# A change to a kernel

A Trainium2 kernel in raw Bass. Each change is traced through the code before it is run; then its result is given, and at the end why.

## The inputs

From the reference program:

~~~python
kernel_name = 'mk_gnn_ffn_d1_gnn_r32_8a3d21'
~~~

The reference program's inputs, by name, type and shape:

~~~text
x: float32 [10000, 512]
src: int32 [10000]
dst: int32 [10000]
edge_attr_512: float32 [10000, 512]
L0_gnn_Wm: float32 [512, 512]
L0_gnn_bm: float32 [512]
L0_gnn_Wu: float32 [512, 1024]
L0_gnn_bu: float32 [512]
L0_gnn_gamma: float32 [512]
L0_gnn_beta: float32 [512]
L0_ffn_gate_w: float32 [512, 16]
L0_ffn_w1: float32 [16, 512, 64]
L0_ffn_b1: float32 [16, 64]
L0_ffn_w2: float32 [16, 64, 512]
L0_ffn_b2: float32 [16, 512]
L0_ffn_sw1: float32 [512, 64]
L0_ffn_sb1: float32 [64]
L0_ffn_sw2: float32 [64, 512]
L0_ffn_sb2: float32 [512]
~~~

## The kernel

This version passes the check below. Parts that the changes do not touch are left out, as marked.

~~~python
from contextlib import ExitStack
import concourse.bass as bass
from concourse import mybir
P = 128
ALU = mybir.AluOpType
ACT = mybir.ActivationFunctionType
F32 = mybir.dt.float32
I32 = mybir.dt.int32
BF16 = mybir.dt.bfloat16
AX_X = mybir.AxisListType.X
EPS = 1e-5
CREDIT = 2
class At:
    def __init__(self, pair, half):
        self.pair, self.half = pair, half
# ... lines 16 to 23 left out
    def within(self, count):
        return not self.static or 0 <= self.n < count
# ... lines 26 to 29 left out
    def freed(self):
        return self.n + 1
    @property
    def landed(self):
        return (self.pair + 1) * 16
    @property
    def landed_before(self):
        return self.pair * 16
def alone(eng):
    eng.nop(nofuse=True)
def for_tiles(eng, count, lead, lag, step):
    first = (lag + 1) // 2 * 2
    pairs_end = (count - lead) // 2
    for k in range(-lead, first):
        step(At(k // 2, k % 2))
    with eng.Fori(first // 2, pairs_end) as pair:
        step(At(pair, 0))
        step(At(pair, 1))
    for k in range(2 * pairs_end, count + lag):
        step(At(k // 2, k % 2))
def gnn_then_expert_choice_ffn(nc, x, src, dst, dst_c, edge_attr, WmN, bm, WuT, bu, gamma, beta,
                               gate, w1, b1, w2, b2, sw1, sb1, sw2, sb2, out):
    N, D = x.shape
    EDGES = edge_attr.shape[0]
    DC = D // P
    _, NT = src.shape
    TAIL = N - (NT - 1) * P
    assert EDGES == N and NT * P >= N
    E, _, H = w1.shape
    CAP = N // E
    SLOT_P = 125
    SLOT_G = CAP // SLOT_P
    assert SLOT_P * SLOT_G == CAP and D == DC * P
    TOK = NT * P
    CH = P // E
# ... lines 65 to 67 left out
    RL = CL // RQ
    assert RQ * RL == CL
    AW = D + 1
    TW = D + E
# ... lines 72 to 75 left out
    TRASH = N + 1
    assert TRASH + P <= AROWS
    agg = nc.dram_tensor("agg", (AROWS, AW), F32, kind="Internal").ap()
    fused_w_d = nc.dram_tensor("fused_w_d", (P, DC * D), F32, kind="Internal").ap()
# ... lines 80 to 86 stand in the diff
            return scope.enter_context(nc.sbuf_tensor(name, shape, dt))
        def sem(name):
            return whole.enter_context(nc.semaphore(name))
        def pair_of(name):
            return [sem(f"{name}0"), sem(f"{name}1")]
        bank = [whole.enter_context(nc.psum_tensor(f"bank{i}", [P, 512], F32)) for i in range(8)]
        ident = sb("ident", [P, P])
# ... lines 94 to 96 left out
        def node_slot(t):
            return nodes[:, bass.ds(t.n * D, D)]
        def rows(ap, t, last):
            return ap[(NT - 1) * P:(NT - 1) * P + TAIL, :] if last else ap[bass.ds(t.n * P, P), :]
        zeros_done, const_in, fused_stored = sem("zeros_done"), sem("const_in"), sem("fused_stored")
        p0_pool, p0_dve, p0_pe, fused_copied, parts_ready = [sem(s) for s in ("p0_pool", "p0_dve", "p0_pe", "fused_copied", "parts_ready")]
# ... lines 103 to 169 left out
        scattered = pair_of("scattered")
        p1_const = sem("p1_const")
        src_picked = sem("src_picked")
        x_raw, x_stats, x_eps, x_rstd = sem("x_raw"), sem("x_stats"), sem("x_eps"), sem("x_rstd")
        g_raw, g_stats, g_eps, g_rstd = sem("g_raw"), sem("g_stats"), sem("g_eps"), sem("g_rstd")
        x_norm, x_turned, x_turned_sb = sem("x_norm"), sem("x_turned"), sem("x_turned_sb")
        g_norm, msg_ready, same_ready, earlier = sem("g_norm"), sem("msg_ready"), sem("same_ready"), sem("earlier")
        idx_step, idx_ready = sem("idx_step"), sem("idx_ready")
        sums, sums_sb, left, left_sb = sem("sums"), sem("sums_sb"), sem("left"), sem("left_sb")
# ... lines 179 to 188 left out
        def credit(eng, *sems):
            for s in sems:
                eng.sem_inc(s, CREDIT)
        with ExitStack() as scope, nc.Block() as block:
            def two(name, shape, dt=F32):
                return [sb(f"{name}{b}", shape, dt, scope) for b in range(2)]
            wul_sb = sb("wul_sb", [P, DC, D], scope=scope)
            bu_sb = sb("bu_sb", [P, D], scope=scope)
# ... lines 197 to 199 left out
            dst_f = sb("dst_f", [P, NT], scope=scope)
            to_trash = sb("to_trash", [P, NT], scope=scope)
            trash_row = sb("trash_row", [P, 1], scope=scope)
            before = sb("before", [P, P], scope=scope)
            x_t, xg, ea = two("x_t", [P, D]), two("xg", [P, D]), two("ea", [P, D])
            dst_row = two("dst_row", [P, P], I32)
            src_idx, dst_idx = two("src_idx", [P, 1], I32), two("dst_idx", [P, 1], I32)
            xs6, gs6 = two("xs6", [P, 6]), two("gs6", [P, 6])
            xs, gs = two("xs", [P, 5]), two("gs", [P, 5])
            xn, msg, xT = two("xn", [P, D]), two("msg", [P, D]), two("xT", [P, D])
            same, prior, n_prior, moved = two("same", [P, P]), sb("prior", [P, P], scope=scope), two("n_prior", [P, 1]), two("moved", [P, 1])
            sum_sb, degree = two("sum_sb", [P, AW]), two("degree", [P, 1])
            ps_turn, ps_left, ps_sum = bank[0:2], bank[2:4], bank[4:6]
# ... lines 213 to 274 left out
            def _(act):
                credit(act, x_turned_sb, sums_sb)
                def step(k):
                    t = k + -1
                    if t.within(NT):
                        act.wait_ge(sums, t.done)
                        act.wait_ge(scattered[t.half], t.landed_before)
                        nc.scalar.copy(sum_sb[t.half][:, D:D + 1], degree[t.half][:])
                        nc.scalar.copy(sum_sb[t.half][:, 0:D], ps_sum[t.half][:]).then_inc(sums_sb, 1)
                    t = k + 1
                    if t.within(NT):
                        act.wait_ge(x_turned, t.done)
                        act.wait_ge(left, t.freed)
                        nc.scalar.copy(xT[t.half][:], ps_turn[t.half][:]).then_inc(x_turned_sb, 1)
                for_tiles(act, NT, 1, 4, step)
            @block.vector
            def _(dve):
                credit(dve, x_raw, x_stats, g_raw, g_stats, x_norm, g_norm, msg_ready, same_ready, earlier, idx_step, idx_ready, left_sb)
                dve.wait_ge(w1_in, 80)
                dve.wait_ge(p1_const, 3)
                nc.vector.tensor_copy(dst_f[:], dst_col[:]).then_inc(p1_const, 1)
                dve.wait_ge(p1_const, 4)
                nc.vector.tensor_scalar(to_trash[:], dst_f[:], -1.0, trash_row[:], ALU.mult, ALU.add).then_inc(p1_const, 1)
                nc.vector.tensor_tensor(bu_sb[:], bu_sb[:], fused_b_sb[:], ALU.add).then_inc(p1_const, 1)
                dve.wait_ge(p1_const, 6)
                def stats(t, data, arrived, six, raw, two_, stats_done, free):
                    dve.wait_ge(arrived[t.half], t.landed)
                    alone(dve)
                    nc.vector.bn_stats(six[t.half][:], data[t.half][:]).then_inc(raw, 1)
                    dve.wait_ge(raw, t.done)
                    dve.wait_ge(free, t.freed)
# ... lines 306 to 334 stand in the diff
                        dve.wait_ge(sums_sb, t.freed)
                        nc.vector.tensor_scalar(same[b][:], dst_row[b][:], dst_f[:, column], 0.0, ALU.is_equal, ALU.add,
                                                accum_out=degree[b][:]).then_inc(same_ready, 1)
                        dve.wait_ge(same_ready, t.done)
                        nc.vector.tensor_tensor_reduce(out=prior[:], in0=same[b][:], in1=before[:], scale=1.0, scalar=0.0,
                                                       op0=ALU.mult, op1=ALU.add, accum_out=n_prior[b][:]).then_inc(earlier, 1)
                        stats(t, xg, xg_in, gs6, g_raw, gs, g_stats, g_norm)
                    t2 = k + 2
                    if t2.within(NT):
                        stats(t2, x_t, x_in, xs6, x_raw, xs, x_stats, x_norm)
                    if t.within(NT):
                        dve.wait_ge(earlier, t.done)
                        nc.vector.tensor_scalar(moved[b][:], n_prior[b][:], 1.0, to_trash[:, column], ALU.min, ALU.mult).then_inc(idx_step, 1)
                for_tiles(dve, NT, 2, 4, step)
            @block.tensor
            def _(pe):
                credit(pe, x_turned, left, sums)
                pe.wait_ge(w1_in, 80)
                def step(k):
                    b = k.half
                    if k.within(NT):
                        pe.wait_ge(x_turned_sb, k.done)
                        pe.wait_ge(left_sb, k.freed)
                        for c in range(DC):
                            mm = nc.tensor.matmul(ps_left[b][:], xT[b][:, c * P:(c + 1) * P], wul_sb[:, c, :],
                                                  start=(c == 0), stop=(c == DC - 1))
                        mm.then_inc(left, 1)
                    t = k + 1
                    if t.within(NT):
                        pe.wait_ge(x_norm, t.done)
                        pe.wait_ge(x_turned_sb, t.freed)
                        for c in range(DC):
                            mm = nc.tensor.transpose(ps_turn[t.half][:, c * P:(c + 1) * P], xn[t.half][:, c * P:(c + 1) * P], ident[:])
                        mm.then_inc(x_turned, 1)
                    if k.within(NT):
                        pe.wait_ge(msg_ready, k.done)
                        pe.wait_ge(same_ready, k.done)
                        pe.wait_ge(sums_sb, k.freed)
                        nc.tensor.matmul(ps_sum[b][:], same[b][:], msg[b][:], start=True, stop=True).then_inc(sums, 1)
                for_tiles(pe, NT, 1, 0, step)
        c2_in = sem("c2_in")
        ag_in, y_in, xr_in = pair_of("ag_in"), pair_of("y_in"), pair_of("xr_in")
        table_stored, hidden_stored = pair_of("table_stored"), pair_of("hidden_stored")
        ag_turned, ag_turned_sb, upd = sem("ag_turned"), sem("ag_turned_sb"), sem("upd")
        deg_max, deg_inv, deg_turned, no_edge_ready = sem("deg_max"), sem("deg_inv"), sem("deg_turned"), sem("no_edge_ready")
        y_raw, y_stats, y_eps, y_rstd, y_bias, y_norm = [sem(f"y_{s}") for s in ("raw", "stats", "eps", "rstd", "bias", "norm")]
# ... lines 381 to 388 stand in the diff
            def two(name, shape, dt=F32):
                return [sb(f"{name}{b}", shape, dt, scope) for b in range(2)]
            fused_sb = sb("fused_sb", [P, DC, D], scope=scope)
# ... lines 392 to 417 stand in the diff
                        sp.wait_ge(deg_max, t.freed)
                        alone(sp)
                        sp.dma_start(ag[t.half][:], agg[bass.ds(t.n * P, P), :]).then_inc(ag_in[t.half], 16)
                    t = k + 3
                    if t.within(NT):
                        last = t.static and t.n == NT - 1
                        sp.wait_ge(y_norm, t.freed)
                        sp.dma_start(y_t[t.half][0:TAIL if last else P, :], rows(x, t, last)).then_inc(y_in[t.half], 16)
                    t = k
                    if t.within(NT):
                        last = t.static and t.n == NT - 1
                        sp.wait_ge(x1_ready, t.freed)
                        sp.dma_start(res[t.half][0:TAIL if last else P, :], rows(x, t, last)).then_inc(xr_in[t.half], 16)
                    t = k + -3
                    if t.within(NT):
                        sp.wait_ge(z_norm, t.done)
                        sp.dma_start(table[bass.ds(t.n * P, P), 0:D], z[t.half][:]).then_inc(table_stored[t.half], 16)
# ... lines 435 to 441 stand in the diff
                        sp.wait_ge(s[t.half], t.landed)
            @block.gpsimd
            def _(pool):
                credit(pool, y_eps, y_rstd, y_bias, o_eps, o_rstd, z_eps, z_rstd, z_bias, res_ready)
                pool.wait_ge(c2_in, 96)
                def step(k):
                    t = k + -1
                    if t.within(NT):
                        rstd_on_pool(pool, t, os_[t.half], o_stats, o_eps, o_rstd)
                    t = k + -2
                    if t.within(NT):
                        rstd_on_pool(pool, t, zs[t.half], z_stats, z_eps, z_rstd, z_bias)
                    t = k + -1
                    if t.within(NT):
                        b = t.half
                        pool.wait_ge(xr_in[b], t.landed)
                        nc.gpsimd.tensor_tensor(res[b][:], res[b][:], beta_sb[:], ALU.add).then_inc(res_ready, 1)
                    t = k + 2
                    if t.within(NT):
                        rstd_on_pool(pool, t, ys[t.half], y_stats, y_eps, y_rstd, y_bias)
                for_tiles(pool, NT, 2, 2, step)
            @block.scalar
            def _(act):
                credit(act, y_norm, u_gelu, ag_turned_sb, z_norm, z_turned_sb, hidden_sb)
                def step(k):
                    t = k + -3
                    if t.within(NT):
                        act.wait_ge(z_bias, t.done)
                        act.wait_ge(z_turned, t.freed)
                        act.wait_ge(table_stored[t.half], t.landed_before)
                        nc.scalar.activation(z[t.half][:], node_slot(t), ACT.Identity, bias=zs[t.half][:, 4:5],
                                             scale=zs[t.half][:, 3:4]).then_inc(z_norm, 1)
                    t = k + 1
                    if t.within(NT):
                        act.wait_ge(ag_turned, t.done)
                        act.wait_ge(upd, t.done - 1)
                        nc.scalar.copy(agT[:], ps_agT[:]).then_inc(ag_turned_sb, 1)
                    t = k + -1
                    if t.within(NT):
                        act.wait_ge(u_ready, t.done)
                        nc.scalar.activation(upd_sb[t.half][:], upd_sb[t.half][:], ACT.Gelu).then_inc(u_gelu, 1)
                    t = k + 1
                    if t.within(NT):
                        act.wait_ge(y_bias, t.done)
                        act.wait_ge(o_ready, t.freed)
                        nc.scalar.activation(yn[t.half][:], y_t[t.half][:], ACT.Identity, bias=ys[t.half][:, 4:5],
# ... lines 488 to 500 stand in the diff
            def _(dve):
                credit(dve, y_raw, y_stats, o_raw, o_stats, z_raw, z_stats, deg_max, deg_inv, no_edge_ready,
                       u_ready, o_ready, o_gamma, x1_ready, logit_sb)
                dve.wait_ge(c2_in, 96)
                def stats(t, data, six, raw, two_, stats_done, free):
                    alone(dve)
                    nc.vector.bn_stats(six[t.half][:], data).then_inc(raw, 1)
                    dve.wait_ge(raw, t.done)
                    dve.wait_ge(free, t.freed)
                    alone(dve)
                    nc.vector.bn_aggr(two_[t.half][:, 0:2], six[t.half][:]).then_inc(stats_done, 1)
                def step(k):
                    t = k + -1
                    if t.within(NT):
                        b = t.half
                        dve.wait_ge(upd, t.done)
                        dve.wait_ge(deg_inv, t.done)
                        dve.wait_ge(x1_ready, t.freed)
                        nc.vector.scalar_tensor_tensor(upd_sb[b][:], ps_upd[b][:], deg[b][:, 1:2], node_slot(t),
                                                       ALU.mult, ALU.add).then_inc(u_ready, 1)
                    t = k + 1
                    if t.within(NT):
                        b = t.half
                        dve.wait_ge(deg_turned, t.done)
                        dve.wait_ge(upd, t.freed)
                        nc.vector.tensor_scalar(no_edge[b][:], ps_deg[0:3, 0:P], 0.0, -1.0, ALU.is_equal, ALU.mult).then_inc(no_edge_ready, 1)
                        dve.wait_ge(u_ready, t.freed)
                        nc.vector.tensor_scalar(deg[b][:, 0:1], ag[b][:, D:D + 1], 1.0, None, ALU.max).then_inc(deg_max, 1)
                    t = k + -2
                    if t.within(NT):
                        b = t.half
                        dve.wait_ge(o_rstd, t.done)
                        nc.vector.scalar_tensor_tensor(upd_sb[b][:], upd_sb[b][:], os_[b][:, 0:1], gamma_sb[:],
                                                       ALU.subtract, ALU.mult).then_inc(o_gamma, 1)
                        dve.wait_ge(o_gamma, t.done)
                        dve.wait_ge(res_ready, t.done)
                        nc.vector.scalar_tensor_tensor(node_slot(t), upd_sb[b][:], os_[b][:, 3:4], res[b][:],
                                                       ALU.mult, ALU.add).then_inc(x1_ready, 1)
                    t = k + 1
                    if t.within(NT):
                        dve.wait_ge(deg_max, t.done)
                        nc.vector.reciprocal(deg[t.half][:, 1:2], deg[t.half][:, 0:1]).then_inc(deg_inv, 1)
                    t = k + -1
                    if t.within(NT):
                        dve.wait_ge(u_gelu, t.done)
                        dve.wait_ge(y_norm, t.done)
# ... lines 547 to 554 stand in the diff
                        stats(t, upd_sb[t.half][:], os6, o_raw, os_, o_stats, x1_ready)
                    t = k + -2
                    if t.within(NT):
                        dve.wait_ge(x1_ready, t.done)
                        stats(t, node_slot(t), zs6, z_raw, zs, z_stats, z_norm)
                    t = k + 2
                    if t.within(NT):
                        dve.wait_ge(y_in[t.half], t.landed)
                        stats(t, y_t[t.half][:], ys6, y_raw, ys, y_stats, y_norm)
# ... lines 564 to 570 stand in the diff
                    if t.within(NT):
                        b = t.half
                        pe.wait_ge(ag_in[b], t.landed)
                        pe.wait_ge(ag_turned_sb, t.done - 1)
                        for c in range(DC):
                            mm = nc.tensor.transpose(ps_agT[:, c * P:(c + 1) * P], ag[b][:, c * P:(c + 1) * P], ident[:])
                        mm.then_inc(ag_turned, 1)
                        pe.wait_ge(no_edge_ready, t.done - 1)
                        nc.tensor.transpose(ps_deg[0:3, 0:P], ag[b][:, D:D + 1].to_broadcast([P, 3]), ident[:]).then_inc(deg_turned, 1)
                    if k.within(NT):
                        b = k.half
                        pe.wait_ge(ag_turned_sb, k.done)
                        pe.wait_ge(u_ready, k.freed)
                        for c in range(DC):
                            nc.tensor.matmul(ps_upd[b][:], agT[:, c * P:(c + 1) * P], fused_sb[:, c, :],
                                             start=(c == 0), stop=False)
                        pe.wait_ge(no_edge_ready, k.done)
                        nc.tensor.matmul(ps_upd[b][:], no_edge[b][:], fused_b3[:], start=False, stop=True).then_inc(upd, 1)
                    t = k + -5
# ... lines 590 to 605 stand in the diff
                        pe.wait_ge(z_turned_sb, t.done - 1)
                        for c in range(DC):
                            mm = nc.tensor.transpose(ps_zT[:, c * P:(c + 1) * P], z[t.half][:, c * P:(c + 1) * P], ident[:])
                        mm.then_inc(z_turned, 1)
                for_tiles(pe, NT, 1, 5, step)
        BITS = 30
        TRI = 3
        NTRI = -(-NT // TRI)
        assert NT == (NTRI - 1) * TRI + 1 and NTRI < BITS
        TURN = 4
        c3_in, h_in, prob_stored = sem("c3_in"), pair_of("h_in"), sem("prob_stored")
# ... lines 617 to 624 stand in the diff
            prob = sb("prob", [P, TB, E], scope=scope)
            stat = sb("stat", [P, NT], scope=scope)
            mine = sb("mine", [P, E], scope=scope)
            same_e = sb("same_e", [P, P], scope=scope)
# ... lines 629 to 632 left out
            hits = marks[:, 0:CL]
            one = sb("one", [P, 1], scope=scope)
            cand, kth, bit, keep = [sb(n, [P, 1], I32, scope) for n in ("cand", "kth", "bit", "keep")]
            count, n_gt, need = [sb(n, [P, 1], scope=scope) for n in ("count", "n_gt", "need")]
# ... lines 637 to 644 stand in the diff
            def _(sp):
                sp.dma_start(sw2_sb[0:H, :], sw2).then_inc(c3_in, 16)
                sp.dma_start(sw2_sb[H:H + 1, :], sb2).then_inc(c3_in, 16)
                sp.dma_start(sb1_sb[:], sb1).then_inc(c3_in, 16)
# ... lines 649 to 658 stand in the diff
                            sp.dma_start(out[(NT - 1) * P:N, :], nodes[0:TAIL, (NT - 1) * D:NT * D]).then_inc(out_stored, 16)
                        else:
                            sp.wait_ge(added_pool, k.done)
                            alone(sp)
                            sp.dma_start(out[bass.ds(k.n * (TRI * P), TRI * P), :].rearrange("(a p) n -> p a n", p=P),
                                         nodes[:, bass.ds(k.n * (TRI * D), TRI * D)].rearrange("p (a n) -> p a n", a=TRI)).then_inc(out_stored, 16)
                for_tiles(sp, NTRI, 2, 0, step)
                sp.wait_ge(fin_dve, 14)
                for c in range(CH):
                    sp.dma_start(rank_d[:, c * RQ:(c + 1) * RQ, :].rearrange("e q l -> e (q l)"),
                                 marks[c * E:(c + 1) * E, :]).then_inc(rank_stored, 16)
                sp.wait_ge(out_stored, 16 * NTRI)
                sp.wait_ge(rank_stored, 16 * CH)
            @block.gpsimd
            def _(pool):
                credit(pool, added_pool)
# ... lines 675 to 678 left out
                nc.gpsimd.affine_select(out=prob[:, NT - 1, :], in_=prob[:, NT - 1, :], compare_op=ALU.is_ge, fill=-1.0,
                                        base=TAIL - 1, pattern=[[0, E]], channel_multiplier=-1).then_inc(p3_pool, 1)
                pool.wait_ge(p3_pool, 2)
                pool.dma_start(table.rearrange("(t p) w -> p t w", p=P)[:, :, D:TW], prob[:, 0:NT, :]).then_inc(prob_stored, 16)
                def step(k):
                    if k.within(NTRI - 1):
                        rest = nodes[:, bass.ds(k.n * (TRI * D) + D, (TRI - 1) * D)]
                        pool.wait_ge(copied, k.done)
                        nc.gpsimd.tensor_tensor(rest, rest, tmp[k.half][:], ALU.add).then_inc(added_pool, 1)
                for_tiles(pool, NTRI - 1, 0, 0, step)
                pool.wait_ge(prob_stored, 16)
            @block.scalar
            def _(act):
                credit(act, h_gelu, copied)
                act.wait_ge(p3_dve, 4)
                nc.scalar.activation(prob[:, 0:NT, :], lg[:, 0:NT, :], ACT.Exp).then_inc(p3_act, 1)
                act.wait_ge(c3_in, 48)
                act.wait_ge(p3_pool, 2)
                nc.scalar.copy(ties[:].rearrange("p (j c e) -> p j c e", j=TPC, c=CH),
                               prob[:].rearrange("p (c j) e -> p j c e", j=TPC)).then_inc(p3_act, 1)
                for j in range(0, TPC, TURN):
                    n = min(TURN, TPC - j)
                    act.wait_ge(p3_pe, j // TURN + 1)
                    nc.scalar.copy(search[:, j * P:(j + n) * P], ps_turn[j // TURN][:, 0:n * P]).then_inc(p3_act, 1)
                def step(k):
# ... lines 704 to 711 stand in the diff
                        act.wait_ge(shared, k.done)
                        act.wait_ge(added_pool, k.freed)
                        for j in range(1, TRI):
                            ins = nc.scalar.copy(tmp[b][:, (j - 1) * D:j * D], ps_shared[b][j][:])
                        ins.then_inc(copied, 1)
                for_tiles(act, NTRI, 2, 0, step)
            @block.vector
            def _(dve):
                credit(dve, added_dve)
# ... lines 721 to 727 left out
                for h in hid:
                    nc.vector.memset(h[H:H + 1, :], 1.0)
# ... lines 730 to 758 left out
                def step(k):
                    if k.within(NTRI):
                        count_reached(k.n)
                        dve.wait_ge(shared, k.done)
                        first = nodes[:, bass.ds(k.n * (TRI * D), D)]
                        nc.vector.tensor_tensor(first, first, ps_shared[k.half][0][:], ALU.add).then_inc(added_dve, 1)
                        keep_bit(k.n)
# ... lines 766 to 774 left out
                def scan(out_, in_, start):
                    return nc.vector.tensor_tensor_scan(out_, one[:].to_broadcast([P, CL]), in_, start, ALU.mult, ALU.add)
                fin(nc.vector.tensor_scalar(hits, search[:], kth_f, 0.0, ALU.is_gt, ALU.add, accum_out=n_gt[:]))
# ... lines 778 to 781 left out
                fin(nc.vector.tensor_scalar(need[:], ps_count[:, 4:5], -1.0, float(CAP), ALU.mult, ALU.add))
                fin(nc.vector.tensor_tensor(need[:], need[:], ps_count[:, 8:9], ALU.subtract))
                fin(nc.vector.scalar_tensor_tensor(search[:], ties[:], need[:], search[:], ALU.is_le, ALU.mult))
                fin(nc.vector.tensor_tensor(hits, hits, search[:], ALU.add))
                fin(nc.vector.tensor_reduce(count[:], hits, AX_X, ALU.add))
                dve.wait_ge(fin_pe, 3)
                fin(nc.vector.tensor_copy(need[:], ps_count[:, 12:13]))
                fin(scan(ties[:], hits, need[:]))
                row = marks[:].rearrange("p (q l) -> p q l", q=RQ)
                row_ties = ties[:].rearrange("p (q l) -> p q l", q=RQ)
                fin(nc.vector.tensor_copy(row[:, :, 1:RL + 1], row_ties))
                fin(nc.vector.tensor_copy(row[:, 1:RQ, 0:1], row_ties[:, 0:RQ - 1, RL - 1:RL]))
# ... lines 794 to 800 stand in the diff
                    turn = nc.tensor.transpose(ps_turn[j // TURN][:, j % TURN * P:(j % TURN + 1) * P],
                                               ties[:, j * P:(j + 1) * P], ident[:])
                    if j % TURN == TURN - 1 or j == TPC - 1:
                        turn.then_inc(p3_pe, 1)
                pe.wait_ge(p3_act, 5)
                pe.wait_ge(c3_in, 48)
                def total(n):
                    pe.wait_ge(count_ready, n + 1)
# ... lines 809 to 814 stand in the diff
                        pe.wait_ge(added_dve, k.freed)
                        pe.wait_ge(copied, k.freed)
                        for j in range(1 if is_last(k) else TRI):
# ... lines 818 to 824 stand in the diff
                pe.wait_ge(keep_ready, BITS + 1)
                nc.tensor.matmul(ps_count[:, 4:5], same_e[:], n_gt[:], start=True, stop=True).then_inc(fin_pe, 1)
                nc.tensor.matmul(ps_count[:, 8:9], earlier_c[:], count[:], start=True, stop=True).then_inc(fin_pe, 1)
                pe.wait_ge(fin_dve, 9)
                nc.tensor.matmul(ps_count[:, 12:13], earlier_c[:], count[:], start=True, stop=True).then_inc(fin_pe, 1)
# ... lines 830 to 832 left out
        c4_pool, c4_dve = sem("c4_pool"), sem("c4_dve")
        started, in_row, row_picked, tok_cmp, tok_sum, tok_idx_ready, add_idx_ready, score_ready = [
            sem(s) for s in ("started", "in_row", "row_picked", "tok_cmp", "tok_sum", "tok_idx_ready", "add_idx_ready", "score_ready")]
        e_turned, e_turned_sb, e_hidden, e_gelu, e_out, e_scaled = [
            sem(s) for s in ("e_turned", "e_turned_sb", "e_hidden", "e_gelu", "e_out", "e_scaled")]
# ... lines 838 to 849 left out
        with ExitStack() as scope, nc.Block() as block:
            def two(name, shape, dt=F32):
                return [sb(f"{name}{b}", shape, dt, scope) for b in range(2)]
# ... lines 853 to 862 left out
            ps_turn, ps_hid, ps_out, ps_row = bank[0:2], bank[2:4], bank[4:6], bank[6]
# ... lines 864 to 866 left out
                def step(k):
                    t = k + 4
                    if t.within(E):
                        b = t.half
                        sp.wait_ge(row_picked, t.freed)
                        sp.wait_ge(in_row, t.freed)
                        alone(sp)
                        sp.dma_start(ranks[b][:, 0:RL + 1], rank_d[bass.ds(t.n, 1)].rearrange("a r l -> (a r) l")).then_inc(rank_in[b], 16)
                    t = k + 1
                    if t.within(E):
                        b, e = t.half, bass.ds(t.n, 1)
                        sp.wait_ge(e_out, Item(t, 0).expert_freed)
                        sp.dma_start(w1_sb[b][:], w1[e].rearrange("a (c p) h -> p (a c) h", p=P)).then_inc(we_in[b], 16)
                        sp.dma_start(w2_sb[b][0:H, :], w2[e].rearrange("a h n -> (a h) n")).then_inc(we_in[b], 16)
                        sp.dma_start(w2_sb[b][H:H + 1, :], b2[e, :]).then_inc(we_in[b], 16)
                        sp.dma_start(b1_sb[b][:], b1[e].rearrange("a h o -> (a h) o")).then_inc(we_in[b], 16)
# ... lines 883 to 892 left out
                def step(k):
                    t = k + 2
                    if t.within(E):
                        b = t.half
                        pool.wait_ge(tok_idx_ready, t.done)
                        pool.wait_ge(e_turned, Item(t, 0).expert_freed)
                        pool.wait_ge(score_ready, t.freed)
                        alone(pool)
                        for g in range(G):
                            nc.gpsimd.indirect_dma_start(
                                toks[b][:, g, :], None, table, bass.IndirectOffsetOnAxis(tok_idx[b][:, g:g + 1], 0),
                            ).then_inc(tok_in[b], 16)
                    if k.within(E):
                        b = k.half
                        pool.wait_ge(e_scaled, Item(k, G - 1).done)
                        pool.wait_ge(add_idx_ready, k.done)
                        t = k + -1
                        if not (k.static and k.n == 0):
                            pool.wait_ge(added[t.half], all_landed(t))
                        alone(pool)
                        for g in range(G):
                            nc.gpsimd.indirect_dma_start(
                                out, bass.IndirectOffsetOnAxis(add_idx[b][:, g:g + 1], 0), y[b][:, g, :], None,
                                compute_op=ALU.add).then_inc(added[b], 16)
# ... lines 917 to 923 left out
                def step(k):
                    if k.within(E):
                        b = k.half
                        act.wait_ge(we_in[b], (k.pair + 1) * 64)
                        act.wait_ge(e_hidden, k.done)
                        act.wait_ge(e_out, Item(k, 0).expert_freed)
                        nc.scalar.activation(hT[b][0:H, 0:NA], ps_hid[0][0:H, 0:NA], ACT.Gelu_apprx_tanh, bias=b1_sb[b][:])
                        nc.scalar.activation(hT[b][0:H, NA:CAP], ps_hid[1][0:H, 0:CAP - NA], ACT.Gelu_apprx_tanh,
                                             bias=b1_sb[b][:]).then_inc(e_gelu, 1)
                    t = k + 1
                    if t.within(E):
                        for g in range(G):
                            it = Item(t, g)
                            act.wait_ge(e_turned, it.done)
                            act.wait_ge(e_hidden, t.freed)
                            nc.scalar.copy(tokT[t.half][:, :, g * SLOT_P:(g + 1) * SLOT_P],
                                           ps_turn[it.half][:].rearrange("p (c q) -> p c q", c=DC)[:, :, 0:SLOT_P]).then_inc(e_turned_sb, 1)
# ... lines 941 to 988 left out
            def _(pe):
# ... lines 990 to 994 left out
                def step(k):
                    if k.within(E):
# ... lines 997 to 1000 left out
                        for bank_, lo, hi in ((ps_hid[0], 0, NA), (ps_hid[1], NA, CAP)):
                            for c in range(DC):
                                mm = nc.tensor.matmul(bank_[0:H, 0:hi - lo], w1_sb[b][:, c, :], tokT[b][:, c, lo:hi],
# ... lines 1004 to 1006 left out
                    if t.within(E):
                        for g in range(G):
# ... lines 1009 to 1011 left out
                            for c in range(DC):
                                mm = nc.tensor.transpose(ps_turn[it.half][:, c * P:c * P + SLOT_P],
# ... lines 1014 to 1024 left out
                    if t.within(E):
# ... lines 1026 to 1028 left out
                        for g in range(G):
                            mm = nc.tensor.matmul(ps_row[0:SLOT_P, g * (RL + 1):(g + 1) * (RL + 1)],
# ... lines 1031 to 1061 left out
~~~

## The check

Each version is built for the chip and then run in the instruction-level simulator with its race detector on. The run must end, and the outputs must be finite and agree with the reference within bounds. A version can fail by a data race, a semaphore race, a deadlock, NaN or inf, wrong values, a read of memory that it has not written, or a refusal by the build. The simulator fills memory that was never written with NaN and refuses most reads of bytes that still belong to an earlier tile.

## Change 1, to the kernel above

~~~diff
--- before.py
+++ after.py
@@ -80,7 +80,7 @@
     fused_b_d = nc.dram_tensor("fused_b_d", (P, D), F32, kind="Internal").ap()
     fused_b3_d = nc.dram_tensor("fused_b3_d", (3, D), BF16, kind="Internal").ap()
     table = nc.dram_tensor("table", (TOK, TW), F32, kind="Internal").ap()
-    hidden_d = nc.dram_tensor("hidden_d", (H, TOK), F32, kind="Internal").ap()
+    hidden_d = nc.dram_tensor("hidden_d", (P, NT * H), F32, kind="Internal").ap()
     rank_d = nc.dram_tensor("rank_d", (E, P, RL + 1), F32, kind="Internal").ap()
     with ExitStack() as whole:
         def sb(name, shape, dt=F32, scope=whole):
@@ -306,29 +306,31 @@
                     alone(dve)
                     nc.vector.bn_aggr(two_[t.half][:, 0:2], six[t.half][:]).then_inc(stats_done, 1)
                 def step(k):
-                    t = k + -1
-                    if t.within(NT):
-                        dve.wait_ge(left, t.done)
-                        dve.wait_ge(idx_step, t.done)
-                        nc.vector.tensor_tensor(node_slot(t), ps_left[t.half][:], bu_sb[:], ALU.add).then_inc(left_sb, 1)
-                        dve.wait_ge(scattered[t.half], t.landed_before)
-                        nc.vector.tensor_tensor(dst_idx[t.half][:], moved[t.half][:], dst_f[:, bass.ds(t.n, 1)], ALU.add).then_inc(idx_ready, 1)
                     t = k + 1
                     b, column = t.half, bass.ds(t.n, 1)
+                    prev = k + -1
+                    if prev.within(NT):
+                        dve.wait_ge(idx_step, prev.done)
+                        dve.wait_ge(scattered[prev.half], prev.landed_before)
+                        nc.vector.tensor_tensor(dst_idx[prev.half][:], moved[prev.half][:], dst_f[:, bass.ds(prev.n, 1)], ALU.add).then_inc(idx_ready, 1)
+                    if t.within(NT):
+                        dve.wait_ge(x_rstd, t.done)
+                        dve.wait_ge(x_turned, t.freed)
+                        nc.vector.tensor_scalar(xn[b][:], x_t[b][:], xs[b][:, 0:1], xs[b][:, 3:4],
+                                                ALU.subtract, ALU.mult).then_inc(x_norm, 1)
                     if k.within(NT):
                         dve.wait_ge(g_rstd, k.done)
                         dve.wait_ge(sums, k.freed)
                         nc.vector.tensor_scalar(msg[k.half][:], xg[k.half][:], gs[k.half][:, 0:1], gs[k.half][:, 3:4],
                                                 ALU.subtract, ALU.mult).then_inc(g_norm, 1)
-                    if t.within(NT):
-                        dve.wait_ge(x_rstd, t.done)
-                        dve.wait_ge(x_turned, t.freed)
-                        nc.vector.tensor_scalar(xn[b][:], x_t[b][:], xs[b][:, 0:1], xs[b][:, 3:4],
-                                                ALU.subtract, ALU.mult).then_inc(x_norm, 1)
                     if k.within(NT):
                         dve.wait_ge(g_norm, k.done)
                         dve.wait_ge(ea_in[k.half], k.landed)
                         nc.vector.tensor_tensor(msg[k.half][:], msg[k.half][:], ea[k.half][:], ALU.add).then_inc(msg_ready, 1)
+                    prev = k + -1
+                    if prev.within(NT):
+                        dve.wait_ge(left, prev.done)
+                        nc.vector.tensor_tensor(node_slot(prev), ps_left[prev.half][:], bu_sb[:], ALU.add).then_inc(left_sb, 1)
                     if t.within(NT):
                         dve.wait_ge(dr_in[b], t.landed)
                         dve.wait_ge(sums, t.freed)
@@ -381,8 +383,8 @@
         o_raw, o_stats, o_eps, o_rstd = [sem(f"o_{s}") for s in ("raw", "stats", "eps", "rstd")]
         z_raw, z_stats, z_eps, z_rstd, z_bias = [sem(f"z_{s}") for s in ("raw", "stats", "eps", "rstd", "bias")]
         u_ready, u_gelu, o_ready, o_gamma, x1_ready, res_ready = [sem(s) for s in ("u_ready", "u_gelu", "o_ready", "o_gamma", "x1_ready", "res_ready")]
-        z_norm, z_turned, z_turned_sb, hidden, logits, hidden_sb, logit_sb = [
-            sem(s) for s in ("z_norm", "z_turned", "z_turned_sb", "hidden", "logits", "hidden_sb", "logit_sb")]
+        z_norm, z_turned, z_turned_sb, heads, hidden_sb, logit_sb = [
+            sem(s) for s in ("z_norm", "z_turned", "z_turned_sb", "heads", "hidden_sb", "logit_sb")]
         logit_scope = whole.enter_context(ExitStack())
         lg = sb("lg", [P, NT, E], scope=logit_scope)
         with ExitStack() as scope, nc.Block() as block:
@@ -392,26 +394,25 @@
             fused_b3 = sb("fused_b3", [3, D], BF16, scope)
             no_edge = two("no_edge", [3, P], BF16)
             gamma_sb, beta_sb = [sb(n, [P, D], scope=scope) for n in ("gamma_sb", "beta_sb")]
-            sw1_sb = sb("sw1_sb", [P, DC, H], scope=scope)
-            gate_sb = sb("gate_sb", [P, DC, E], scope=scope)
+            heads_sb = sb("heads_sb", [P, DC, H + E], scope=scope)
             ag, agT = two("ag", [P, AW]), sb("agT", [P, D], scope=scope)
             y_t, yn, res = two("y_t", [P, D]), two("yn", [P, D]), two("res", [P, D])
             upd_sb, z, zT = two("upd_sb", [P, D]), two("z", [P, D]), sb("zT", [P, D], scope=scope)
             deg = two("deg", [P, 2])
             ys6, os6, zs6 = two("ys6", [P, 6]), two("os6", [P, 6]), two("zs6", [P, 6])
             ys, os_, zs = two("ys", [P, 5]), two("os_", [P, 5]), two("zs", [P, 5])
-            hid = two("hid", [H, P])
-            ps_agT, ps_upd, ps_zT, ps_hidden, ps_logits, ps_deg = bank[0], bank[1:3], bank[3], bank[4], bank[5:7], bank[7]
+            hid = two("hid", [P, H])
+            ps_agT, ps_upd, ps_zT, ps_heads, ps_deg = bank[0], bank[1:3], bank[3], bank[4:6], bank[7]
             @block.sync
             def _(sp):
                 sp.dma_start(fused_sb[:].rearrange("p c n -> p (c n)"), fused_w_d).then_inc(c2_in, 16)
                 sp.dma_start(fused_b3[:], fused_b3_d).then_inc(c2_in, 16)
                 sp.dma_start(gamma_sb[:], gamma.partition_broadcast(P)).then_inc(c2_in, 16)
                 sp.dma_start(beta_sb[:], beta.partition_broadcast(P)).then_inc(c2_in, 16)
-                sp.dma_start(sw1_sb[:], sw1.rearrange("(c p) n -> p c n", p=P)).then_inc(c2_in, 16)
-                sp.dma_start(gate_sb[:], gate.rearrange("(c p) n -> p c n", p=P)).then_inc(c2_in, 16)
-                def step(k):
-                    t = k + 2
+                sp.dma_start(heads_sb[:, :, 0:H], sw1.rearrange("(c p) n -> p c n", p=P)).then_inc(c2_in, 16)
+                sp.dma_start(heads_sb[:, :, H:H + E], gate.rearrange("(c p) n -> p c n", p=P)).then_inc(c2_in, 16)
+                def step(k):
+                    t = k + 3
                     if t.within(NT):
                         sp.wait_ge(ag_turned, t.freed)
                         sp.wait_ge(deg_turned, t.freed)
@@ -435,7 +436,7 @@
                     t = k + -6
                     if t.within(NT):
                         sp.wait_ge(hidden_sb, t.done)
-                        sp.dma_start(hidden_d[:, bass.ds(t.n * P, P)], hid[t.half][:]).then_inc(hidden_stored[t.half], 16)
+                        sp.dma_start(hidden_d[:, bass.ds(t.n * H, H)], hid[t.half][:]).then_inc(hidden_stored[t.half], 16)
                 for_tiles(sp, NT, 4, 6, step)
                 for t in (At((NT - 2) // 2, (NT - 2) % 2), At((NT - 1) // 2, (NT - 1) % 2)):
                     for s in (table_stored, hidden_stored):
@@ -488,13 +489,13 @@
                                              scale=ys[t.half][:, 3:4]).then_inc(y_norm, 1)
                     t = k + -5
                     if t.within(NT):
-                        act.wait_ge(hidden, t.done)
+                        act.wait_ge(heads, t.done)
                         act.wait_ge(hidden_stored[t.half], t.landed_before)
-                        nc.scalar.copy(hid[t.half][:], ps_hidden[0:H, 0:P]).then_inc(hidden_sb, 1)
+                        nc.scalar.copy(hid[t.half][:], ps_heads[t.half][:, 0:H]).then_inc(hidden_sb, 1)
                     t = k + -4
                     if t.within(NT):
                         act.wait_ge(z_turned, t.done)
-                        act.wait_ge(logits, t.done - 1)
+                        act.wait_ge(heads, t.done - 1)
                         nc.scalar.copy(zT[:], ps_zT[:]).then_inc(z_turned_sb, 1)
                 for_tiles(act, NT, 1, 7, step)
             @block.vector
@@ -547,8 +548,8 @@
                         nc.vector.tensor_tensor(upd_sb[t.half][:], upd_sb[t.half][:], yn[t.half][:], ALU.add).then_inc(o_ready, 1)
                     t = k + -6
                     if t.within(NT):
-                        dve.wait_ge(logits, t.done)
-                        nc.vector.tensor_copy(lg[:, bass.ds(t.n, 1), :].rearrange("p a e -> p (a e)"), ps_logits[t.half][:, 0:E]).then_inc(logit_sb, 1)
+                        dve.wait_ge(heads, t.done)
+                        nc.vector.tensor_copy(lg[:, bass.ds(t.n, 1), :].rearrange("p a e -> p (a e)"), ps_heads[t.half][:, H:H + E]).then_inc(logit_sb, 1)
                     t = k + -1
                     if t.within(NT):
                         dve.wait_ge(o_ready, t.done)
@@ -564,7 +565,7 @@
                 for_tiles(dve, NT, 2, 6, step)
             @block.tensor
             def _(pe):
-                credit(pe, ag_turned, deg_turned, upd, z_turned, hidden, logits)
+                credit(pe, ag_turned, deg_turned, upd, z_turned, heads)
                 pe.wait_ge(c2_in, 96)
                 def step(k):
                     t = k + 1
@@ -590,16 +591,12 @@
                     if t.within(NT):
                         b = t.half
                         pe.wait_ge(z_turned_sb, t.done)
-                        pe.wait_ge(hidden_sb, t.done - 1)
-                        for c in range(DC):
-                            mm = nc.tensor.matmul(ps_hidden[0:H, 0:P], sw1_sb[:, c, :], zT[:, c * P:(c + 1) * P],
-                                                  start=(c == 0), stop=(c == DC - 1))
-                        mm.then_inc(hidden, 1)
+                        pe.wait_ge(hidden_sb, t.freed)
                         pe.wait_ge(logit_sb, t.freed)
                         for c in range(DC):
-                            mm = nc.tensor.matmul(ps_logits[b][:, 0:E], zT[:, c * P:(c + 1) * P], gate_sb[:, c, :],
+                            mm = nc.tensor.matmul(ps_heads[b][:, 0:H + E], zT[:, c * P:(c + 1) * P], heads_sb[:, c, :],
                                                   start=(c == 0), stop=(c == DC - 1))
-                        mm.then_inc(logits, 1)
+                        mm.then_inc(heads, 1)
                     t = k + -4
                     if t.within(NT):
                         pe.wait_ge(z_norm, t.done)
@@ -617,8 +614,8 @@
         p3_pool, p3_dve, p3_act, p3_pe = sem("p3_pool"), sem("p3_dve"), sem("p3_act"), sem("p3_pe")
         cand_ready, count_ready, total_ready, keep_ready, bit_ready, kth_ready = [
             sem(s) for s in ("cand_ready", "count_ready", "total_ready", "keep_ready", "bit_ready", "kth_ready")]
-        h_gelu, shared, added_dve, added_pool, copied, out_stored = [
-            sem(s) for s in ("h_gelu", "shared", "added_dve", "added_pool", "copied", "out_stored")]
+        h_turned, h_gelu, shared, added_dve, added_pool, copied, out_stored = [
+            sem(s) for s in ("h_turned", "h_gelu", "shared", "added_dve", "added_pool", "copied", "out_stored")]
         rank_stored, fin_dve, fin_pe = sem("rank_stored"), sem("fin_dve"), sem("fin_pe")
         TB = CH * TPC
         with ExitStack() as scope, nc.Block() as block:
@@ -637,8 +634,10 @@
             sw2_sb = sb("sw2_sb", [H + 1, D], scope=scope)
             sb1_sb = sb("sb1_sb", [H, 1], scope=scope)
             hid = [sb(f"hid3{b}", [H + 1, TRI * P], scope=scope) for b in range(2)]
+            pre = [sb(f"pre3{b}", [P, TRI * H], scope=scope) for b in range(2)]
             tmp = [sb(f"tmp3{b}", [P, (TRI - 1) * D], scope=scope) for b in range(2)]
-            ps_shared, ps_turn, ps_count = [bank[0:3], bank[3:6]], bank[5:8], bank[6]
+            ps_shared, ps_turn, ps_count = [bank[0:3], bank[3:6]], bank[4:7], bank[6]
+            ps_hidT = bank[7]
             def is_last(t):
                 return t.static and t.n == NTRI - 1
             @block.sync
@@ -649,10 +648,10 @@
                 def step(k):
                     t = k + 2
                     if t.within(NTRI):
-                        b, tokens = t.half, P if is_last(t) else TRI * P
-                        sp.wait_ge(shared, t.freed)
+                        b, cols = t.half, H if is_last(t) else TRI * H
+                        sp.wait_ge(h_turned, t.freed)
                         alone(sp)
-                        sp.dma_start(hid[b][0:H, 0:tokens], hidden_d[:, bass.ds(t.n * (TRI * P), tokens)]).then_inc(h_in[b], 16)
+                        sp.dma_start(pre[b][:, 0:cols], hidden_d[:, bass.ds(t.n * (TRI * H), cols)]).then_inc(h_in[b], 16)
                     if k.within(NTRI):
                         sp.wait_ge(added_dve, k.done)
                         if is_last(k):
@@ -704,8 +703,9 @@
                     t = k + 1
                     if t.within(NTRI):
                         b, tokens = t.half, P if is_last(t) else TRI * P
-                        act.wait_ge(h_in[b], t.landed)
-                        nc.scalar.activation(hid[b][0:H, 0:tokens], hid[b][0:H, 0:tokens], ACT.Gelu_apprx_tanh,
+                        act.wait_ge(h_turned, t.done)
+                        act.wait_ge(shared, t.freed)
+                        nc.scalar.activation(hid[b][0:H, 0:tokens], ps_hidT[0:H, 0:tokens], ACT.Gelu_apprx_tanh,
                                              bias=sb1_sb[:]).then_inc(h_gelu, 1)
                     if k.within(NTRI - 1):
                         b = k.half
@@ -794,7 +794,7 @@
                 fin(nc.vector.tensor_copy(marks[:, 0:1], need[:]))
             @block.tensor
             def _(pe):
-                credit(pe, shared)
+                credit(pe, shared, h_turned)
                 pe.sem_inc(total_ready, 1)
                 pe.wait_ge(p3_act, 2)
                 for j in range(TPC):
@@ -809,6 +809,14 @@
                     pe.wait_ge(keep_ready, n + 1)
                     nc.tensor.matmul(ps_count[:, 0:1], same_e[:], count[:], start=True, stop=True).then_inc(total_ready, 1)
                 def step(k):
+                    t = k + 1
+                    if t.within(NTRI):
+                        pe.wait_ge(h_in[t.half], t.landed)
+                        pe.wait_ge(h_gelu, t.done - 1)
+                        alone(pe)
+                        for j in range(1 if is_last(t) else TRI):
+                            mm = nc.tensor.transpose(ps_hidT[0:H, j * P:(j + 1) * P], pre[t.half][:, j * H:(j + 1) * H], ident[:])
+                        mm.then_inc(h_turned, 1)
                     if k.within(NTRI):
                         b = k.half
                         pe.wait_ge(h_gelu, k.done)
@@ -818,7 +826,7 @@
                             mm = nc.tensor.matmul(ps_shared[b][j][:], hid[b][:, j * P:(j + 1) * P], sw2_sb[:], start=True, stop=True)
                         mm.then_inc(shared, 1)
                         total(k.n)
-                for_tiles(pe, NTRI, 0, 0, step)
+                for_tiles(pe, NTRI, 2, 0, step)
                 for n in range(NTRI, BITS):
                     total(n)
                 pe.wait_ge(fin_dve, 4)
~~~

### Trace

1. The hunks in order.
 - `hidden_d` changes from `(H, TOK)` to `(P, NT * H)`.
 - Phase 1 vector: the `left`/`node_slot` add moves below the message add, `dst_idx` now comes first with its own waits, and `xn` now precedes `msg`.
 - Semaphores `hidden` and `logits` become `heads`.
 - `sw1_sb` and `gate_sb` become `heads_sb [P, DC, H+E]`; `hid` becomes `[P, H]`; banks 4 and 5 hold `ps_heads`, and bank 6 is idle.
 - The sync queue prefetches `ag` at `k + 3`, and the store goes to `hidden_d[:, n*H...]`.
 - Scalar and vector both read `ps_heads`; the tensor queue runs one matmul group.
 - Phase 3: new semaphore `h_turned`, new buffers `pre30/pre31`, `ps_turn` in banks 4..6, `ps_hidT` in bank 7. Sync loads `pre`, tensor transposes it, scalar applies the activation from PSUM, and the tensor lead becomes 2.

2. The counters first. `credit` adds 2; `freed` is n+1, which is 2 plus tiles 0..n-2. `t.done - 1` is used as "previous tile done", so `done` is n+3. The credit for tile 0 satisfies both `freed` = 1 and `done - 1` = 2.

3. Phase 1: does the late `left` wait form a cycle? Vector step k needs `left` of k-1. Tensor step k-1 issues that first, after `x_turned_sb(k-1)` and `left_sb(k-3)`; the latter comes from vector step k-2. Tensor step k-2 must have ended, which needs `msg_ready(k-2)` and `same_ready(k-2)`, both from earlier vector steps. `xn(k+1)` waits for `x_turned(k-1)`, issued in tensor step k-2. `msg(k)` waits for `sums(k-2)`, also tensor step k-2. At k = 5, every wait reaches back to tensor step 4 at most, and tensor step 4 needs only vector steps up to 4. No cycle in the printed waits. The pool lines of this phase are left out.

4. Phase 1 memory. `dst_idx` still waits on `idx_step` (its `moved` input) and `scattered` (its reuse). The second message operation still waits on `g_norm, k.done`, so its read of `msg` is fenced even though it now directly follows the writer. `ps_left` is rewritten only after `left_sb, k.freed`, which still counts the moved add. The dropped early wait on `left` protected neither `dst_idx` nor `xn`: their own lines do that.

5. Phase 2, `ag` at `k + 3`. Two buffers: tile 2 is fetched at sync step -1 after `ag_turned`, `deg_turned`, `deg_max` for tile 0. Tensor step -1 and vector step -1 produce these. Vector step -2 ends with statistics of y(0), loaded at sync step -3, so it can reach step -1.
 Middle trip k = 10: sync waits for tile 11. Tensor step 10 starts with tile 11, loaded at sync step 8. Its predecessor step 9 needs `u_ready(7)`, `hidden_sb(2)`, `logit_sb(2)`, and `z_norm(5)`. The z buffer for tile 5 needs the table store of tile 3, sync step 6. Vector step 9 needs `res_ready(7)`, loaded at sync step 7. Scalar step 9 needs the hidden store of tile 2, sync step 8, and the table store of tile 4, sync step 7. All lie behind sync step 10.
 The sync lead is 4, so `k + 3` first reaches tile 0 at k = -3; the dynamic pairs end at k ≤ NT-5, so t ≤ NT-2.

6. Phase 2 operands. `c2_in` still receives six increments of 16, hence 96. The two loads fill columns 0:H and H:H+E of `heads_sb`, all of it. The matmul contracts 128 rows: `zT` chunk as stationary gives 128 tokens, `heads_sb[:, c, :]` gives H+E columns. `hid` has H+1 partitions in phase 3, so H ≤ 127, and E divides into 128, so H+E ≤ 255, under the 512-column bank. One accumulation group per bank, the first with `start`, so no second group clears its bits.

7. Reuse of `ps_heads`: rewriting bank 4 for tile 2 waits for `hidden_sb` and `logit_sb` of tile 0, hence both readers. `zT` is overwritten after `heads, t.done - 1`, the single group that reads it. Scalar issues `hid(k-5)` before `zT(k-4)`; tensor step k needs `z_turned_sb(k-5)` from scalar step k-1. No cycle.

8. Do the two readers collide? Scalar reads `ps_heads[t.half][:, 0:H]` and vector reads `ps_heads[t.half][:, H:H + E]`, both after `heads, t.done`, with no order between them. Formerly these were bank 4 and banks 5/6. The Trainium skill's PSUM page says that scalar and vector reads of one bank and quadrant at once raise a collision on silicon, disjoint columns included. This is a real hazard on the chip. For the check, both are reads of disjoint bytes, so no result depends on their order in memory; whether the race detector counts two reads in one bank is not settled by any printed line. This stays open as a possible B.

9. `hidden_d` path. Tile n occupies columns n*H..(n+1)*H, one row per token. The store waits for `hidden_sb, t.done`, and reuse of `hid` waits for `hidden_stored, landed_before`. The sync queue's closing loop names both halves of `hidden_stored` for the last two tiles. Phase 3 reads columns n*3H for groups of three, and only H for the last: with NT = 3(NTRI-1)+1 that ends exactly at NT*H.

10. Phase 3 banks. `ps_turn` occupies 4, 5, 6, overlapping `ps_shared[1][1]`, `ps_shared[1][2]` and `ps_count`. Tensor waits `p3_act, 5`: Exp, ties and three copies of `ps_turn`. All copies are finished before those banks are reused. Bank 7 belongs to `ps_hidT` alone, and three transposes take 384 columns of 512.

11. Phase 3 handshakes. Group 0: sync step -2 loads `pre0`; tensor step -1 waits `h_in`, passes `h_gelu >= 2` by credit, transposes and raises `h_turned` to 3; scalar step -1 waits 3 and writes `hid[0]`. Tensor step 0 waits `h_gelu(0)` before transposing group 1, so bank 7 is not overwritten under its reader.
 Group 2: `pre0` is reloaded after `h_turned(0)`; `hid[0]` is rewritten after `shared, t.freed`, that is, after group 0's matmuls. That wait replaces the one that sync used to hold.
 Cycle test: tensor step k needs the load from sync step k-1, which follows `added_dve(k-2)`, produced from tensor step k-2; scalar step k-1 needs `h_turned(k)` and `shared(k-1)` from tensor step k-1. All are earlier.

12. Last group and legality. With lead 2, dynamic k ends by NTRI-3, so `k + 1` never reaches the last group dynamically; the last one is static and uses one transpose from the H columns loaded. A transpose of `[128, H]` gives `[H, 128]`, float throughout. Scalar may read PSUM, and it waited `c3_in, 48` for the bias. The ones row H of `hid` is not touched. `total(k.n)` is still called for each group and then up to `BITS`. `pre` adds 24·H bytes per partition, under 3.1 KB; the total cannot be formed from the printed lines.

13. Every write-read and reuse pair has a wait, and no cycle appears. The riskiest new access is the shared read of `ps_heads` by scalar and vector; `pe.wait_ge(hidden_sb, t.freed)` with `pe.wait_ge(logit_sb, t.freed)` closes it against the writer, but not reader against reader. Two unordered reads most likely go through the check, so a pass is forecast, with a bank conflict as the main alternative.

Verdict before the run: it passes the check (chance of passing: 71 in 100).

### Result

The version failed with a data race.

~~~text
PsumBankConflict: PSUM bank conflict (core 0): DVE READ(bank4) and the earlier Activation READ(bank4) both use PSUM bank 4, partitions 0-31, and nothing orders them: the earlier instruction is Activation instruction #711 and engine DVE is only synchronized with Activation instructions through #710.
Prior Instruction I-1777 : ACT TensorCopy wait:S[hidden_stored0]>=592 out=[dt.float32@hid0_set:[[64, 128], [1, 64]]] in=[dt.float32@bank4_set:[[512, 128], [1, 64]]]  update:S[hidden_sb]++1
Current Instruction I-2358 : DVE TensorCopy wait:S[heads]>=77 out=[dt.float32@lg_set+1184:[[1264, 128], [1, 16]]] in=[dt.float32@bank4_set+64:[[512, 128], [1, 16]]]  update:S[logit_sb]++1
~~~

## Trying a fix

Step 8 found it. Both `heads>=77` and `hidden_stored0>=592` give tile 74. Vector reads it in step 80, where the `u_gelu` wait that ordered scalar's earlier reads has ended at NT = 79. Vector must await `hidden_sb` of the same tile.

~~~diff
--- before.py
+++ after.py
@@ -550,4 +550,5 @@
                     if t.within(NT):
                         dve.wait_ge(heads, t.done)
+                        dve.wait_ge(hidden_sb, t.done)
                         nc.vector.tensor_copy(lg[:, bass.ds(t.n, 1), :].rearrange("p a e -> p (a e)"), ps_heads[t.half][:, H:H + E]).then_inc(logit_sb, 1)
                     t = k + -1
~~~

Scalar's read of a tile now ends before vector's; its next read of that bank follows `heads`, whose matmul waited for `logit_sb`. Both `hidden_sb` and `t.done` carry the credit of 2. Vector step k needs scalar step k-1, which needs vector steps up to k-1, so no cycle. No buffer is added. The new phase 3 path may still hide a fault, but its printed bank and buffer waits close. Chance of passing: 88 in 100.

The patched version passed the check.

The pass confirms that the `hidden_sb` wait orders the two reads and brings no deadlock; on a chip the patched version was not run. It cures the fault. The copies of the last five tiles, 74 to 78, can no longer overlap; up to tile 73 the `u_gelu` wait in the same vector step already ordered them. The merged heads stay whole, and the printed lines show no second place to mend.

## Why change 1 failed

The rule that decides is in the message and on the Trainium skill's PSUM page: two engines must not be in one bank and quadrant at once, reads against reads and disjoint columns included. The page measures wrong data and error 1004, so a chip is harmed whenever the reads overlap. Before the change `ps_hidden` was `bank[4]` and `ps_logits` was `bank[5:7]`; separate banks protected the two readers.

The trace in hindsight. Step 8 found the pair and the page's rule, then left it open because "whether the race detector counts two reads in one bank is not settled by any printed line". Step 13 turned that into "Two unordered reads most likely go through the check". Nothing printed supported that, and the page that step 8 cites includes reads against reads.

Step 8's "with no order between them" is too wide. Neither read waits for the other directly, but up to tile 73 vector's `u_gelu` wait for tile k-1 stands ahead of the logits copy and is met only in scalar step k, after the hidden copy of step k-1. Only the tail, past the last `u_gelu` wait, is open. A trace of the middle trips alone would not show the fault.

Of the deciding steps, 2 and 7 hold: `done` = n + 3 agrees with the message, and the matmul does wait for both readers.

To carry over. When a change puts two results into one PSUM bank, check that readers on different engines that touch the same quadrant of it are ordered against each other, not only against the matmul, even if both only read and their columns are disjoint. Check the last steps of a pipeline too, where a wait that ordered them by chance has ended.
